# A change to a kernel

A Trainium2 kernel in Tile for eight cores. Each change is traced through the code before it is run; then its result is given, and at the end why.

## The inputs

From the reference program:

~~~python
kernel_name = 'mk_seq_postln_d1_jaxref_r4_31288a'
~~~

The reference program's inputs, by name, type and shape, before any split over the cores:

~~~text
L0_attn_x: bfloat16 [2, 2048, 256]
L0_attn_Wq: bfloat16 [256, 256]
L0_attn_Wk: bfloat16 [256, 256]
L0_attn_Wv: bfloat16 [256, 256]
L0_attn_Wo: bfloat16 [256, 256]
L0_attn_Wqp: bfloat16 [256, 256]
L0_attn_Wkp: bfloat16 [256, 256]
L0_attn_lambda_raw: bfloat16 [16]
L0_ffn_W1: bfloat16 [8, 256, 512]
L0_ffn_b1: bfloat16 [8, 512]
L0_ffn_W3: bfloat16 [8, 256, 512]
L0_ffn_b3: bfloat16 [8, 512]
L0_ffn_W2: bfloat16 [8, 512, 256]
L0_ffn_b2: bfloat16 [8, 256]
L0_ffn_Wg: bfloat16 [256, 8]
L0_ffn_bg: bfloat16 [8]
L0_ffn_Wf: bfloat16 [256, 256]
L0_ffn_bf: bfloat16 [256]
~~~

## The kernel

This version passes the check below.

~~~python
import math
import concourse.bass as bass
import concourse.tile as tile
from concourse import mybir
FP32 = mybir.dt.float32
BF16 = mybir.dt.bfloat16
I32 = mybir.dt.int32
ACT = mybir.ActivationFunctionType
ALU = mybir.AluOpType
AX = mybir.AxisListType
N_CORES = 8
S = 2048
D = 256
NH = 4
NE = 8
HID = 512
SHIFT = 22.0
HEADROOM = 66.0
L_MIN = 1.0e-26
FP16 = mybir.dt.float16
I16 = mybir.dt.int16
AMP_EPS = 1e-6
LN_EPS = 1e-5
GROUPS = [list(range(8))]
LAST = [0]
BLOCKS = [(0, 512), (512, 512), (1024, 512), (1536, 512)]
def input_shard_spec():
    col = (None, ("core_b", "hbm"))
    return {
        "L0_attn_Wq": col,
        "L0_attn_Wk": col,
        "L0_attn_Wv": col,
        "L0_attn_Wqp": col,
        "L0_attn_Wkp": col,
        "L0_attn_lambda_raw": (("core_b", "hbm"),),
    }
MAGIC = 1597463007.0
ONES = 1.0 + 0x3F80 / 2.0**23
def rsqrt_newton(nc, pool, out, var, mul, eps, n, tag):
    v = pool.tile([128, n], FP32, tag="nv" + tag, name="nv" + tag)
    vh = pool.tile([128, n], FP32, tag="nh" + tag, name="nh" + tag)
    y = pool.tile([128, n], FP32, tag="ny" + tag, name="ny" + tag)
    a = pool.tile([128, n], FP32, tag="na" + tag, name="na" + tag)
    nc.vector.tensor_scalar(v[:], var, mul, eps, op0=ALU.mult, op1=ALU.add)
    nc.vector.tensor_scalar(y[:].bitcast(I32), v[:].bitcast(I32), -0.5, MAGIC, op0=ALU.mult, op1=ALU.add)
    nc.vector.tensor_scalar(vh[:], v[:], -0.5, None, op0=ALU.mult)
    for it in range(2):
        dst = out if it == 1 else y[:]
        nc.vector.tensor_tensor(a[:], y[:], y[:], ALU.mult)
        nc.vector.tensor_tensor(a[:], a[:], vh[:], ALU.mult)
        nc.vector.scalar_tensor_tensor(dst, a[:], 1.5, y[:], op0=ALU.add, op1=ALU.mult)
def ln_stats(nc, pool, x, eng, T):
    st = pool.tile([128, 6], FP32, tag="ln_st", name="ln_st")[0:T]
    mv = pool.tile([128, 2], FP32, tag="ln_mv", name="ln_mv")[0:T]
    v = pool.tile([128, 1], FP32, tag="ln_v", name="ln_v")[0:T]
    vh = pool.tile([128, 1], FP32, tag="ln_vh", name="ln_vh")[0:T]
    y = pool.tile([128, 3], FP32, tag="ln_y", name="ln_y")[0:T]
    nc.vector.bn_stats(st, x)
    nc.vector.bn_aggr(mv, st)
    eng.tensor_scalar(v, mv[:, 1:2], LN_EPS, None, op0=ALU.add)
    eng.tensor_scalar(y[:, 0:1].bitcast(I32), v.bitcast(I32), -0.5, MAGIC, op0=ALU.mult, op1=ALU.add)
    eng.tensor_scalar(vh, v, -0.5, None, op0=ALU.mult)
    for i in range(2):
        a = pool.tile([128, 1], FP32, tag=f"ln_a{i}", name="ln_a")[0:T]
        eng.tensor_scalar(a, y[:, i : i + 1], y[:, i : i + 1], vh, op0=ALU.mult, op1=ALU.mult)
        eng.tensor_scalar(y[:, i + 1 : i + 2], a, 1.5, y[:, i : i + 1], op0=ALU.add, op1=ALU.mult)
    return mv[:, 0:1], y[:, 2:3]
def ln_stats_act(nc, pool, x, eps, T):
    st = pool.tile([128, 6], FP32, tag="ln_st", name="ln_st")[0:T]
    mv = pool.tile([128, 2], FP32, tag="ln_mv", name="ln_mv")[0:T]
    sd = pool.tile([128, 1], FP32, tag="ln_v", name="ln_sd")[0:T]
    rs = pool.tile([128, 1], FP32, tag="ln_vh", name="ln_rs")[0:T]
    nc.vector.bn_stats(st, x)
    nc.vector.bn_aggr(mv, st)
    nc.scalar.activation(sd, mv[:, 1:2], ACT.Sqrt, bias=eps[0:T])
    nc.vector.reciprocal(rs, sd)
    return mv[:, 0:1], rs
def kernel(tc, ins, outs):
    ET = mybir.EngineType
    with tc.manual_schedule(engines={ET.PE, ET.Activation, ET.DVE, ET.SP, ET.Pool}):
        _body(tc, ins, outs)
def _body(tc, ins, outs):
    nc = tc.nc
    out = outs[0]
    x = ins["L0_attn_x"]
    pid = nc.sync.partition_id()
    bidx = pid // 4
    ctx_pools = []
    def open_pool(cm):
        p = cm.__enter__()
        ctx_pools.append(cm)
        return p
    const = open_pool(tc.sbuf_pool(name="const", bufs=1))
    feat = open_pool(tc.sbuf_pool(name="feat", bufs=1))
    prep = open_pool(tc.sbuf_pool(name="prep", bufs=1))
    wts = open_pool(tc.sbuf_pool(name="wts", bufs=1))
    work = open_pool(tc.sbuf_pool(name="work", bufs=2))
    psS = open_pool(tc.psum_pool(name="psS", bufs=3))
    psR = open_pool(tc.psum_pool(name="psR", bufs=1))
    late, turn = [False], [0]
    def ring2(shape, dt, name):
        turn[0] ^= 1
        return psR.tile(shape, dt, tag="mo"[turn[0]], name=name)
    def ring(shape, dt, name):
        return ring2(shape, dt, name) if late[0] else psS.tile(shape, dt, tag="S", name=name)
    def kview(a, p=128):
        return a[:, :].rearrange("(c p) n -> p c n", p=p)
    ident = const.tile([128, 128], FP32, name="ident")
    identb = const.tile([128, 128], BF16, name="identb")
    nc.gpsimd.memset(ident[:], 1.0)
    nc.gpsimd.affine_select(
        out=ident[:], in_=ident[:], pattern=[[-1, 128]], compare_op=ALU.is_equal,
        fill=0.0, base=0, channel_multiplier=1,
    )
    nc.scalar.preload_act_table(ACT.Softplus)
    xs = feat.tile([128, 16, D], BF16, tag="xs", name="xs")
    xv = x[bass.ds(bidx, 1), :, :].rearrange("o (n p) d -> p (o n) d", p=128)
    for c in range(4):
        nc.sync.dma_start(out=xs[:, 4 * c : 4 * c + 4, :], in_=xv[:, 4 * c : 4 * c + 4, :])
    wqk = const.tile([128, 2, 128], BF16, name="wqk")
    wph = const.tile([128, 2, 128], BF16, name="wph")
    wv = const.tile([128, 2, 64], BF16, name="wv")
    lamb = const.tile([128, 1], BF16, name="lamb")
    nc.scalar.dma_start(out=wqk[:, :, 0:64], in_=kview(ins["L0_attn_Wq"]))
    nc.scalar.dma_start(out=wqk[:, :, 64:128], in_=kview(ins["L0_attn_Wk"]))
    nc.scalar.dma_start(out=wph[:, :, 0:64], in_=kview(ins["L0_attn_Wqp"]))
    nc.scalar.dma_start(out=wph[:, :, 64:128], in_=kview(ins["L0_attn_Wkp"]))
    nc.scalar.dma_start(out=wv[:], in_=kview(ins["L0_attn_Wv"]))
    for h in range(NH):
        src = ins["L0_attn_lambda_raw"][h : h + 1].unsqueeze(0).broadcast_to([16, 1])
        nc.gpsimd.dma_start(out=lamb[16 * h : 16 * h + 16, :], in_=src)
    idle = prep.tile([128, 512], BF16, tag="an", name="idle")
    nc.vector.memset(idle[:], 0.0)
    for _ in range(8):
        nc.tensor.matmul(
            ring2([128, 512], FP32, "warm")[:], lhsT=idle[:, 0:128], rhs=idle[:], start=True, stop=True
        )
    W13 = wts.tile([128, NE, 4, HID], BF16, name="W13")
    Wr = wts.tile([128, NE, HID], BF16, name="Wr")
    W2 = wts.tile([128, NE, 4, D], BF16, name="W2")
    def load13(e):
        nc.sync.dma_start(out=W13[0:64, e], in_=kview(ins["L0_ffn_W1"][e], 64))
        nc.sync.dma_start(out=W13[64:128, e], in_=kview(ins["L0_ffn_W3"][e], 64))
    def load2(e):
        nc.sync.dma_start(out=W2[:, e], in_=kview(ins["L0_ffn_W2"][e]))
    for lo, n in ((0, "L0_ffn_W1"), (64, "L0_ffn_W3")):
        nc.sync.dma_start(
            out=Wr[lo : lo + 64], in_=ins[n][:, 0, :].unsqueeze(0).broadcast_to([64, NE, HID])
        )
    Wo = wts.tile([128, 2, D], BF16, name="Wo")
    Wf = wts.tile([128, 2, D], BF16, name="Wf")
    Wg = wts.tile([128, 2, NE], BF16, name="Wg")
    Wgr = wts.tile([128, NE], BF16, name="Wgr")
    bg = wts.tile([1, NE], BF16, name="bg")
    Wgf = wts.tile([128, 2, NE], FP32, name="Wgf")
    b2T = wts.tile([128, 2, NE], BF16, name="b2T")
    b2f = wts.tile([NE, D], BF16, name="b2f")
    bfb = wts.tile([128, D], BF16, name="bfb")
    XR = wts.tile([128, len(BLOCKS), D], BF16, name="XR")
    nc.sync.dma_start(out=Wo[:], in_=kview(ins["L0_attn_Wo"]))
    nc.sync.dma_start(out=Wg[:], in_=kview(ins["L0_ffn_Wg"]))
    nc.sync.dma_start(out=Wgr[:], in_=ins["L0_ffn_Wg"][0:1, :].broadcast_to([128, NE]))
    nc.sync.dma_start(out=bg[:], in_=ins["L0_ffn_bg"][:].unsqueeze(0))
    nc.sync.dma_start(out=bfb[:], in_=ins["L0_ffn_bf"][:].unsqueeze(0).broadcast_to([128, D]))
    nc.sync.dma_start(out=Wf[:], in_=kview(ins["L0_ffn_Wf"]))
    with nc.allow_non_contiguous_dma("small bias load"):
        for kc in range(2):
            nc.sync.dma_start(
                out=b2T[:, kc, :], in_=ins["L0_ffn_b2"][:, 128 * kc : 128 * kc + 128].rearrange("e p -> p e")
            )
    def load_rows(blocks):
        for I in blocks:
            q0, W = BLOCKS[I]
            n = W // 8
            for b in range(2):
                xr = x[b, q0 : q0 + W, :].rearrange("(k s a) d -> s a k d", s=8, a=16)
                nc.sync.dma_start(
                    out=XR[n * b : n * b + n, I, :],
                    in_=xr[bass.ds(pid, 1)].rearrange("o a k d -> (o a) k d"),
                )
    for e in range(4):
        load13(e)
    load2(0)
    cw = const.tile([1, 2, 64], FP32, name="cw")
    nc.vector.memset(cw[:, 0], -2.04 / 16)
    nc.vector.memset(cw[:, 1], -0.1275 / 16)
    lneps = const.tile([128, 1], FP32, name="lneps")
    nc.vector.memset(lneps[:], LN_EPS)
    halfpi = const.tile([128, 1], FP32, name="halfpi")
    nc.vector.memset(halfpi[:], math.pi / 2)
    scol = const.tile([128, 1], FP32, name="scol")
    nc.vector.memset(scol[0:64, :], 0.25)
    nc.vector.memset(scol[64:128, :], 1.0)
    lcol = const.tile([128, 1], FP32, name="lcol")
    nc.vector.memset(lcol[64:128, :], 1.0)
    nc.vector.tensor_copy(identb[:], ident[:])
    bo = const.tile([128, 8], BF16, name="bo")
    nc.vector.memset(bo[:], 1.0)
    nc.gpsimd.affine_select(
        out=bo[:], in_=bo[:], pattern=[[-16, 8]], compare_op=ALU.is_ge,
        fill=0.0, base=0, channel_multiplier=1,
    )
    nc.gpsimd.affine_select(
        out=bo[:], in_=bo[:], pattern=[[16, 8]], compare_op=ALU.is_ge,
        fill=0.0, base=15, channel_multiplier=-1,
    )
    F = prep.tile([128, 4, S], BF16, tag="F", name="F")
    SelW = prep.tile([128, 16, 8, 16], BF16, name="SelW")
    nc.vector.memset(SelW[:].rearrange("p k g d -> p (k g d)").bitcast(FP32), ONES)
    nc.gpsimd.affine_select(
        out=SelW[:].rearrange("p k g d -> p (k g) d"), in_=SelW[:].rearrange("p k g d -> p (k g) d"),
        pattern=[[-1, 128], [0, 16]], compare_op=ALU.is_equal, fill=0.0, base=0, channel_multiplier=1,
    )
    V1 = feat.tile([128, 16, NH, 32], BF16, name="v1")
    nc.vector.memset(V1[:].rearrange("p n h d -> p (n h d)").bitcast(FP32), 0.0)
    nc.vector.memset(V1[:, :, :, 0:1], 1.0)
    dmask = const.tile([128, 2, 128], BF16, name="dmask")
    nc.vector.memset(dmask[:], 3.0e38)
    nc.gpsimd.affine_select(
        out=dmask[:], in_=dmask[:], pattern=[[0, 2], [1, 128]], compare_op=ALU.is_ge,
        fill=0.0, base=0, channel_multiplier=-1,
    )
    nc.gpsimd.memset(F[64:128, 3, :].bitcast(FP32), ONES)
    def sub(eng, e, k):
        eng.tensor_tensor(
            W13[:, e, 2 * k : 2 * k + 2], W13[:, e, 2 * k : 2 * k + 2],
            Wr[:, e, :].unsqueeze(1).broadcast_to([128, 2, HID]), ALU.subtract,
        )
    QF = [feat.tile([128, S], BF16, name=f"qf{p}") for p in range(2)]
    KF = [feat.tile([128, S], BF16, name=f"kf{p}") for p in range(2)]
    xT = prep.tile([128, 2, S], BF16, tag="xT", name="xT")
    amp = prep.tile([128, S], BF16, tag="amp", name="amp")
    sq = prep.tile([128, S], BF16, tag="sq", name="sq")
    th = prep.tile([128, S], FP16, tag="th", name="th")
    ab = prep.tile([128, S], FP16, tag="ab", name="ab")
    an = prep.tile([128, S], BF16, tag="an", name="an")
    H = [slice(0, 1024), slice(1024, 2048)]
    C = [slice(512 * c, 512 * c + 512) for c in range(4)]
    def proj(dst, w, c):
        for kc in range(2):
            nc.tensor.matmul(dst, lhsT=w[:, kc, :], rhs=xT[:, kc, C[c]], start=(kc == 0), stop=(kc == 1))
    def xpose(c):
        tp = ring2([128, 2, 4, 128], BF16, "tp")
        for kc in range(2):
            for n in range(4):
                nc.tensor.transpose(tp[:, kc, n, :], xs[:, 4 * c + n, 128 * kc : 128 * kc + 128], identb[:])
        nc.vector.tensor_copy(xT[:, :, C[c]].rearrange("p k (n t) -> p k n t", n=4), tp[:])
    pa = [psS.tile([128, 1024], FP32, tag="S", name="pa") for _ in range(2)]
    def proj_a(c):
        proj(pa[c // 2][:, 512 * (c % 2) : 512 * (c % 2) + 512], wqk, c)
    def proj_b(h):
        t = psS.tile([128, 1024], FP32, tag="S", name="pb")
        for c in range(2):
            proj(t[:, 512 * c : 512 * c + 512], wph, 2 * h + c)
        nc.scalar.activation(th[:, H[h]], t[:], ACT.Tanh)
    def inv_rms():
        ss = ring2([128, 128], FP32, "ss")
        for k in range(16):
            nc.tensor.matmul(
                ss[:, 8 * k : 8 * k + 8], lhsT=sq[:, 128 * k : 128 * k + 128], rhs=bo[:], start=True, stop=True
            )
        rs = prep.tile([128, 128], FP32, name="rs")
        rsqrt_newton(nc, prep, rs[:], ss[:], 1.0 / 16.0, AMP_EPS, 128, "amp")
        return rs
    def spread(rs):
        rTp = ring2([128, 128], FP32, "rTp")
        nc.tensor.transpose(rTp[:], rs[:], ident[:])
        rT = prep.tile([128, 128], BF16, name="rT")
        nc.vector.tensor_copy(rT[:], rTp[:])
        return rT
    def norm_amp(c, rT):
        ps = ring2([128, 4, 128], FP32, "ps")
        for k in range(4):
            nc.tensor.matmul(
                ps[:, k, :], lhsT=SelW[:, 4 * c + k].rearrange("p g d -> p (g d)"), rhs=rT[:],
                start=True, stop=True,
            )
        nc.vector.scalar_tensor_tensor(
            an[:, C[c]], amp[:, C[c]], lcol[:, 0:1], ps[:].rearrange("p k t -> p (k t)"),
            op0=ALU.mult, op1=ALU.mult,
        )
    def values(g):
        tv = ring2([128, 8, 64], FP32, "tv")
        for n in range(8):
            for kc in range(2):
                nc.tensor.matmul(
                    tv[:, n, :], lhsT=xT[:, kc, 128 * (8 * g + n) : 128 * (8 * g + n) + 128],
                    rhs=wv[:, kc, :], start=(kc == 0), stop=(kc == 1),
                )
        nc.vector.tensor_copy(V1[:, 8 * g : 8 * g + 8, :, 1:17], tv[:].rearrange("p n (h d) -> p n h d", h=NH))
    def absval(r):
        nc.vector.tensor_scalar(ab[:, r].bitcast(I16), th[:, r].bitcast(I16), 0x7FFF, None, op0=ALU.bitwise_and)
    PI = 3.1415925
    def sincos(r):
        nc.scalar.activation(sn[:, r], th[:, r], ACT.Sin, scale=PI)
        nc.scalar.activation(cs[:, r], ab[:, r], ACT.Sin, scale=-PI, bias=halfpi[:, 0:1])
    def features(r):
        nc.vector.tensor_tensor(F[:, 2, r], sn[:, r], an[:, r], ALU.mult)
        nc.vector.tensor_tensor(F[:, 1, r], cs[:, r], an[:, r], ALU.mult)
        for p in range(2):
            nc.sync.dma_start(out=KF[p][:, r], in_=F[64 + 32 * p : 96 + 32 * p, :, r])
            nc.sync.dma_start(out=QF[p][:, r], in_=F[32 * p : 32 * p + 32, :, r])
    most = const.tile([128, 2, 2], FP32, name="most")
    norms = const.tile([1, 2, 2], FP32, name="norms")
    over = const.tile([64, 2], BF16, name="over")
    def squares(h):
        sq2 = prep.tile([128, S // 2], BF16, tag="sq", name="sq2")
        nc.gpsimd.tensor_tensor(sq2[:], F[:, 0, H[h]], F[:, 0, H[h]], ALU.mult)
        return sq2
    def row_norms(h, sq2):
        s2 = ring2([128, 64], FP32, "s2")
        for k in range(8):
            nc.tensor.matmul(
                s2[:, 8 * k : 8 * k + 8], lhsT=sq2[:, 128 * k : 128 * k + 128], rhs=bo[:], start=True, stop=True
            )
        nc.vector.tensor_reduce(
            most[:, h], s2[:].rearrange("p (k z g) -> p z k g", k=8, z=2), axis=AX.XY, op=ALU.max
        )
        if h:
            nc.vector.tensor_tensor(most[:, 1], most[:, 1], most[:, 0], ALU.max)
        for z in range(2):
            nc.gpsimd.tensor_reduce(norms[:, h, z : z + 1], most[:, h, z : z + 1], axis=AX.C, op=ALU.max)
    def set_shift(h):
        sb = ring2([64, 1], FP32, "sb")
        for z in range(2):
            nc.tensor.matmul(sb[:], lhsT=cw[:, z], rhs=norms[:, h, z : z + 1], start=(z == 0), stop=(z == 1))
        nc.vector.tensor_scalar(
            over[:, h : h + 1], sb[:], (SHIFT + HEADROOM - 2.5) / 16, 0.0, op0=ALU.add, op1=ALU.min
        )
        nc.gpsimd.tensor_copy(F[0:64, 3, H[h]], over[:, h : h + 1].broadcast_to([64, S // 2]))
    xpose(0)
    xpose(1)
    proj_a(0)
    xpose(2)
    proj_a(1)
    nc.scalar.activation(amp[:, H[0]], pa[0][:], ACT.Softplus)
    xpose(3)
    proj_a(2)
    proj_a(3)
    nc.scalar.activation(amp[:, H[1]], pa[1][:], ACT.Softplus)
    nc.scalar.preload_act_table(ACT.Silu)
    nc.vector.tensor_tensor(sq[:, H[0]], amp[:, H[0]], amp[:, H[0]], ALU.mult)
    nc.vector.tensor_scalar(F[:, 0, H[0]], pa[0][:], scol[:, 0:1], None, op0=ALU.mult)
    nc.vector.tensor_tensor(sq[:, H[1]], amp[:, H[1]], amp[:, H[1]], ALU.mult)
    proj_b(0)
    rs = inv_rms()
    sq2 = squares(0)
    proj_b(1)
    nc.scalar.activation(lcol[0:64, :], lamb[0:64, :], ACT.Tanh)
    sc = feat.tile([128, 2, S], BF16, tag="xs", name="sc")
    sn, cs = sc[:, 0], sc[:, 1]
    absval(H[0])
    absval(H[1])
    rT = spread(rs)
    row_norms(0, sq2)
    nc.vector.tensor_scalar(lcol[0:64, :], lcol[0:64, :], 0.125, None, op0=ALU.mult)
    sincos(C[0])
    sincos(C[1])
    sincos(H[1])
    norm_amp(0, rT)
    set_shift(0)
    features(C[0])
    norm_amp(1, rT)
    nc.vector.tensor_scalar(F[:, 0, H[1]], pa[1][:], scol[:, 0:1], None, op0=ALU.mult)
    sq2 = squares(1)
    features(C[1])
    sub(nc.gpsimd, 1, 0)
    sub(nc.gpsimd, 1, 1)
    nc.scalar.preload_act_table(ACT.Exp)
    values(0)
    w_ready = set()
    full, fused = {}, {}
    def full_rows():
        for tag, lo, n in (("F", 0, 4), ("xT", 4, 2), ("amp", 6, 1), ("an", 7, 1)):
            w = prep.tile([128, n, 2, 2, HID], BF16, tag=tag, name="full" + tag)
            for e in range(lo, lo + n):
                full[e] = w[:, e - lo]
        for e in range(NE):
            for w in range(2):
                for half in range(2):
                    nc.sync.dma_start(
                        out=full[e][64 * half : 64 * half + 64, w],
                        in_=W13[64 * w : 64 * w + 64, e, half::2, :],
                    )
    def bias_rows(e):
        nc.sync.dma_start(out=W13[0:1, e, 0, :], in_=ins["L0_ffn_b1"][e : e + 1, :])
        nc.sync.dma_start(out=W13[64:65, e, 0, :], in_=ins["L0_ffn_b3"][e : e + 1, :])
        w_ready.add(e)
    def weight_prep():
        norm_amp(2, rT)
        norm_amp(3, rT)
        for e in range(1, 4):
            load2(e)
        for e in (4, 5):
            load13(e)
            load2(e)
        yield
        values(1)
        row_norms(1, sq2)
        yield
        yield
        yield
        yield
        set_shift(1)
        yield
        features(H[1])
        load_rows((0,))
        for e in (6, 7):
            load13(e)
            load2(e)
        load_rows((1, 2, 3))
        yield
        nc.vector.tensor_tensor(
            Wgf[:], Wg[:], Wgr[:].unsqueeze(1).broadcast_to([128, 2, NE]), ALU.subtract
        )
        nc.vector.tensor_copy(Wgf[0:1, 0, :], bg[:])
        yield
        fp = ring([NE, D], FP32, "fp")
        for kc in range(2):
            nc.tensor.matmul(fp[:], lhsT=b2T[:, kc, :], rhs=Wf[:, kc, :], start=(kc == 0), stop=(kc == 1))
        nc.vector.tensor_scalar(b2f[:], fp[:], 2.0, None, op0=ALU.mult)
        begin(fuse_out(), False)
        for e in (0, 2, 3, 4, 5, 6, 7):
            for k in range(2):
                yield
                sub(nc.vector if e in (0, 2, 3, 5) else nc.gpsimd, e, k)
                if e > 3:
                    yield
            bias_rows(e)
            if e == 0:
                bias_rows(1)
        full_rows()
    def fuse_out():
        W2f = prep.tile([128, len(LAST), 4, D], BF16, tag="th", name="W2f")
        w2T = prep.tile([128, 2, 4, 128], BF16, tag="ab", name="w2T")
        for i, e in enumerate(LAST):
            yield 2.0
            wp = psR.tile([128, 2, 4, 128], BF16, tag="m", name="wp")
            for kc in range(2):
                for hc in range(4):
                    nc.tensor.transpose(wp[:, kc, hc, :], W2[:, e, hc, 128 * kc : 128 * kc + 128], identb[:])
            nc.vector.tensor_copy(w2T[:], wp[:])
            for half in range(2):
                yield 1.5
                wf = psR.tile([128, 2, D], FP32, tag="m", name="wf")
                for hc in range(2):
                    for kc in range(2):
                        nc.tensor.matmul(
                            wf[:, hc], lhsT=w2T[:, kc, 2 * half + hc, :], rhs=Wf[:, kc, :],
                            start=(kc == 0), stop=(kc == 1),
                        )
                nc.vector.tensor_copy(W2f[:, i, 2 * half : 2 * half + 2], wf[:])
            fused[e] = W2f[:, i]
    state = [dict() for _ in BLOCKS]
    safe, smask = [False], [None]
    def score_unit(I, jb, pairs):
        q0, W = BLOCKS[I]
        n = len(pairs)
        w0 = max(0, 128 * jb - q0)
        Sc = psS.tile([128, 2, n, W], FP32, tag="S", name="Sc")
        for i, p in enumerate(pairs):
            for hh in range(2):
                r = slice(64 * hh, 64 * hh + 64)
                nc.tensor.matmul(
                    Sc[:, hh, i, w0:W], lhsT=KF[p][r, 128 * jb : 128 * jb + 128],
                    rhs=QF[p][r, q0 + w0 : q0 + W], start=True, stop=True,
                )
        P = work.tile([128, 2, n, W], BF16, tag="P", bufs=9, name="P")
        if safe[0] and 128 * jb >= q0:
            d = Sc[:, :, :, w0 : w0 + 128]
            nc.vector.tensor_tensor(
                d, d, smask[0][:].unsqueeze(1).unsqueeze(1).broadcast_to([128, 2, n, 128]), ALU.min
            )
        nc.scalar.activation(P[:, :, :, w0:W], Sc[:, :, :, w0:W], ACT.Exp, bias=0.0 if safe[0] else -SHIFT)
        return (I, jb, pairs, w0, P)
    def mask_unit(u):
        I, jb, pairs, w0, P = u
        if 128 * jb >= BLOCKS[I][0] and not safe[0]:
            d = P[:, :, :, w0 : w0 + 128]
            nc.vector.tensor_tensor(
                d, d, dmask[:, 0, :].unsqueeze(1).unsqueeze(1).broadcast_to([128, 2, len(pairs), 128]), ALU.min
            )
    def value_units(units):
        for I, jb, pairs, w0, P in units:
            q0, W = BLOCKS[I]
            st = state[I]
            if "O" not in st:
                st["O"] = psR.tile([128, W], FP32, tag="o", name="O")
            for i, p in enumerate(pairs):
                for hh in range(2):
                    h = 2 * p + hh
                    nc.tensor.matmul(
                        st["O"][32 * h : 32 * h + 32, w0:W], lhsT=V1[:, jb, h, :], rhs=P[:, hh, i, w0:W],
                        start=(jb == 0), stop=(jb == (q0 + W) // 128 - 1), tile_position=(0, 32 * h),
                    )
    low = const.tile([128, len(BLOCKS)], FP32, name="low")
    lows = const.tile([1, 8], FP32, name="lows")
    flag = const.tile([1, 1], I32, name="flag")
    def share_low():
        nb = len(BLOCKS)
        yield 1.5
        tl = ring([nb, 128], FP32, "tl")
        nc.tensor.transpose(tl[:], low[:], ident[:])
        l4 = work.tile([nb, 1], FP32, tag="sm", name="l4")
        nc.vector.tensor_reduce(l4[:], tl[:], axis=AX.X, op=ALU.min)
        yield 1.2
        t1 = ring([1, nb], FP32, "t1")
        nc.tensor.transpose(t1[:], l4[:], ident[0:nb, 0:nb])
        l1 = work.tile([1, 1], FP32, tag="rg", name="l1")
        nc.vector.tensor_reduce(l1[:], t1[:], axis=AX.X, op=ALU.min)
        yield 1.2
        with tc.collective(replica_groups=GROUPS, shared_outs=[lows[:]], sems=1) as cc:
            (sem,) = cc.sems
            inc = cc.remote_dma_broadcast_einops(
                lows[:].unsqueeze(2), l1[:], remote_sem=sem, repeat="R p f -> S p R f"
            )
            cc.wait_inc(sem, inc, acquire=[lows[:]])
        yield 5.0
        l1a = work.tile([1, 1], FP32, tag="nm", name="l1a")
        nc.vector.tensor_reduce(l1a[:], lows[:], axis=AX.X, op=ALU.min)
        nc.vector.tensor_scalar(flag[:], l1a[:], L_MIN, None, op0=ALU.is_le)
    def subtract_max():
        zero = prep.tile([32, S], BF16, tag="sq", name="zero")
        nc.vector.memset(zero[:], 0.0)
        for p in range(2):
            nc.sync.dma_start(out=QF[p][3::4, :], in_=zero[:])
        NQ = S // 128
        Mx = work.tile([128, NH, NQ], FP32, tag="xn", name="Mx")
        mc = work.tile([128, 4], FP32, tag="x2", name="mc")
        cmask = prep.tile([128, 128], FP32, tag="nvamp", name="cmask")
        smask[0] = prep.tile([128, 128], FP32, tag="nhamp", name="smask")
        nc.gpsimd.memset(smask[0][:], 3.0e38)
        nc.gpsimd.affine_select(
            out=smask[0][:], in_=smask[0][:], pattern=[[1, 128]], compare_op=ALU.is_ge,
            fill=-3.0e38, base=0, channel_multiplier=-1,
        )
        nc.gpsimd.memset(cmask[:], 3.0e38)
        nc.gpsimd.affine_select(
            out=cmask[:], in_=cmask[:], pattern=[[-1, 128]], compare_op=ALU.is_ge,
            fill=-3.0e38, base=0, channel_multiplier=1,
        )
        for h in range(NH):
            r = slice(64 * (h % 2), 64 * (h % 2) + 64)
            Q, K = QF[h // 2], KF[h // 2]
            for i in range(NQ):
                n = 128 * (i + 1)
                nch = (n + 511) // 512
                for c in range(nch):
                    w = min(512, n - 512 * c)
                    Sm = psS.tile([128, 512], FP32, tag="S", name="Sm")
                    nc.tensor.matmul(
                        Sm[:, 0:w], lhsT=Q[r, 128 * i : 128 * i + 128], rhs=K[r, 512 * c : 512 * c + w],
                        start=True, stop=True,
                    )
                    if c == nch - 1:
                        nc.vector.tensor_tensor(Sm[:, w - 128 : w], Sm[:, w - 128 : w], cmask[:], ALU.min)
                    nc.vector.tensor_reduce(mc[:, c : c + 1], Sm[:, 0:w], axis=AX.X, op=ALU.max)
                nc.vector.tensor_reduce(Mx[:, h, i : i + 1], mc[:, 0:nch], axis=AX.X, op=ALU.max)
        tm = ring([NH * NQ, 128], FP32, "tm")
        nc.tensor.transpose(tm[:], Mx[:].rearrange("p h i -> p (h i)"), ident[:])
        neg = work.tile([NH * NQ, 2, 128], BF16, tag="x1", name="neg")
        nc.vector.tensor_scalar(neg[:, 0], tm[:], -1.0, None, op0=ALU.mult)
        nc.vector.scalar_tensor_tensor(neg[:, 1], tm[:], -1.0, neg[:, 0], op0=ALU.mult, op1=ALU.subtract)
        for h in range(NH):
            for k in range(2):
                row = 64 * (h % 2) + 4 * k + 3
                nc.sync.dma_start(out=QF[h // 2][row : row + 1, :], in_=neg[NQ * h : NQ * h + NQ, k, :])
    def chain(I):
        q0, W = BLOCKS[I]
        nb = W // 128
        t = 16 * nb
        T = 2 * t
        st = state[I]
        Osb = work.tile([128, W], FP32, tag="Osb", name="Osb")
        nc.vector.tensor_copy(Osb[:], st["O"][:])
        yield 1.3
        Tp = ring([128, nb, NH, 32], FP32, "T")
        for k in range(nb):
            nc.tensor.transpose(
                Tp[:, k].rearrange("p h d -> p (h d)"), Osb[:, 128 * k : 128 * k + 128], ident[:]
            )
        rl = work.tile([128, nb, NH], FP32, tag="rl", name="rl")
        ls = work.tile([128, nb, NH], FP32, tag="x2", name="ls")
        nc.vector.tensor_scalar(ls[:], Tp[:, :, :, 0], L_MIN, None, op0=ALU.max)
        nc.vector.reciprocal(rl[:], ls[:])
        On = work.tile([128, nb, NH, 16], BF16, tag="On", name="On")
        nc.vector.tensor_tensor(
            On[:], Tp[:, :, :, 1:17], rl[:].unsqueeze(3).broadcast_to([128, nb, NH, 16]), ALU.mult
        )
        if not safe[0]:
            nc.vector.tensor_reduce(low[:, I : I + 1], ls[:], axis=AX.XY, op=ALU.min)
        rec = work.tile([t, 8, 64], BF16, tag="rec", name="rec")
        with tc.collective(replica_groups=GROUPS, shared_outs=[rec[:]], sems=1) as cc:
            (sem,) = cc.sems
            inc = cc.remote_dma_broadcast_einops(
                rec[:], On[:].rearrange("p k h d -> p k (h d)"), remote_sem=sem,
                rearrange="R (S a) b c -> S (a b) R c",
            )
            cc.wait_inc(sem, inc, acquire=[rec[:]])
        if I == len(BLOCKS) - 1 and not safe[0]:
            begin(share_low(), True)
        yield 6.0
        At = ring([128, 2, 2, t], BF16, "At")
        for kc in range(2):
            for b in range(2):
                nc.tensor.transpose(
                    At[:, kc, b, :],
                    rec[:, 4 * b + 2 * kc : 4 * b + 2 * kc + 2, :].rearrange("p r c -> p (r c)"),
                    identb[0:t, 0:t],
                )
        At_s = work.tile([128, 2, T], BF16, tag="At_s", name="At_s")
        nc.vector.tensor_copy(At_s[:].rearrange("p k (b t) -> p k b t", b=2), At[:])
        yield 1.0
        ao = ring([T, D], FP32, "ao")
        for kc in range(2):
            nc.tensor.matmul(ao[:], lhsT=At_s[:, kc, :], rhs=Wo[:, kc, :], start=(kc == 0), stop=(kc == 1))
        x1 = work.tile([T, D], FP32, tag="x1", name="x1")
        nc.vector.tensor_tensor(x1[:], ao[:], XR[0:T, I, :], ALU.add)
        mean, rs = ln_stats(nc, work, x1[:], nc.gpsimd, T)
        yield -3.6
        xn = work.tile([T, D], FP32, tag="xn", name="xn")
        nc.vector.tensor_scalar(xn[:], x1[:], mean, rs, op0=ALU.subtract, op1=ALU.mult)
        nc.vector.memset(xn[:, 0:1], 1.0)
        pairs = not late[0]
        if pairs:
            xm = work.tile([T, 4, 2, 64], BF16, tag="xm", name="xm")
            nc.vector.tensor_copy(
                xm[:], xn[:].rearrange("p (k d) -> p k d", k=4).unsqueeze(2).broadcast_to([T, 4, 2, 64])
            )
        xb = work.tile([T, D], FP32, tag="xb", bufs=3, name="xb")
        nc.gpsimd.tensor_scalar(xb[:], x1[:], mean, rs, op0=ALU.subtract, op1=ALU.mult)
        nc.gpsimd.tensor_add(xb[:], xb[:], bfb[0:T])
        st["xb"] = xb
        yield 1.4
        XX = ring([128, 2, 2, T], FP32, "Xt")
        Xt, Xb = XX[:, 0], XX[:, 1].bitcast(BF16).rearrange("p k (a t) -> p (k a) t", a=2)
        for kc in range(2):
            nc.tensor.transpose(Xt[:, kc, :], xn[:, 128 * kc : 128 * kc + 128], ident[0:T, 0:T])
        if pairs:
            for kc in range(4):
                nc.tensor.transpose(Xb[:, kc, :], xm[:, kc].rearrange("p r d -> p (r d)"), identb[0:T, 0:T])
            xTb = work.tile([128, 4, T], BF16, tag="xTb", name="xTb")
            nc.vector.tensor_copy(xTb[:], Xb)
            st["xTb"] = xTb
        xTf = work.tile([128, 2, T], FP32, tag="xTf", name="xTf")
        nc.vector.tensor_copy(xTf[:], Xt)
        xTn = work.tile([128, 2, T], BF16, tag="xTn", bufs=3, name="xTn")
        nc.gpsimd.tensor_copy(xTn[:], xTf[:])
        st["xTn"] = xTn
        yield 1.6
        yield
        lgp = ring([T, NE], FP32, "lgp")
        for kc in range(2):
            nc.tensor.matmul(lgp[:], lhsT=xTf[:, kc, :], rhs=Wgf[:, kc, :], start=(kc == 0), stop=(kc == 1))
        lg = work.tile([T, NE], FP32, tag="lg", name="lg")
        nc.vector.tensor_copy(lg[:], lgp[:])
        m8 = work.tile([T, 8], FP32, tag="m8", name="m8")
        nc.vector.max(m8[:], lg[:])
        nm = work.tile([T, 1], FP32, tag="nm", name="nm")
        nc.vector.tensor_scalar(nm[:], m8[:, 0:1], -1.0, None, op0=ALU.mult)
        yield -1.0
        ex = work.tile([T, NE], FP32, tag="ex", name="ex")
        sm = work.tile([T, 1], FP32, tag="sm", name="sm")
        nc.scalar.activation(ex[:], lg[:], ACT.Exp, bias=nm[:, 0:1], accum_out=sm[:, 0:1])
        yield -1.0
        rg = work.tile([T, 1], FP32, tag="rg", name="rg")
        nc.vector.reciprocal(rg[:], sm[:])
        gk = work.tile([T, NE], FP32, tag="gk", name="gk")
        nc.vector.scalar_tensor_tensor(gk[:], lg[:], m8[:, 1:2], ex[:], op0=ALU.is_ge, op1=ALU.mult)
        g = work.tile([T, NE], FP32, tag="g", bufs=3, name="g")
        nc.vector.tensor_scalar(g[:], gk[:], rg[:, 0:1], 0.5, op0=ALU.mult, op1=ALU.mult)
        st["g"] = g
        yield 1.2
        gTp = ring([NE, T], FP32, "gTp")
        nc.tensor.transpose(gTp[:], g[:], ident[0:T, 0:T])
        gT = work.tile([NE, T], BF16, tag="gT", bufs=3, name="gT")
        nc.vector.tensor_copy(gT[:], gTp[:])
        st["gT"] = gT
    final = len(BLOCKS) - 1
    items = [(I, e) for I in range(final) for e in range(NE)]
    items += [(final, e) for e in range(NE) if e not in LAST] + [(final, e) for e in LAST]
    todo = list(items)
    def next_item():
        if todo:
            I, e = todo[0]
            if ("xTn" if late[0] else "xTb") in state[I] and e in w_ready:
                todo.pop(0)
                return dict(I=I, e=e, T=BLOCKS[I][1] // 4)
        return None
    def up_proj(it, quarters):
        T, e = it["T"], it["e"]
        if "h1p" not in it:
            h13 = psS.tile([128, 2, 512], FP32, tag="S", name="h13")
            it["h1p"], it["h3p"] = (
                h13[:, i, 0 : 4 * T].rearrange("p (c t) -> p c t", c=4) for i in range(2)
            )
        st = state[it["I"]]
        for hc in quarters:
            cols = slice(128 * hc, 128 * hc + 128)
            if late[0]:
                for w, hp in enumerate((it["h1p"], it["h3p"])):
                    for kc in range(2):
                        nc.tensor.matmul(
                            hp[:, hc], lhsT=full[e][:, w, kc, cols], rhs=st["xTn"][:, kc, :],
                            start=(kc == 0), stop=(kc == 1),
                        )
                continue
            for kc in range(4):
                for lo, hp in ((0, it["h1p"]), (64, it["h3p"])):
                    nc.tensor.matmul(
                        hp[:, hc], lhsT=W13[lo : lo + 64, e, kc, cols],
                        rhs=st["xTb"][lo : lo + 64, kc, :], start=(kc == 0), stop=(kc == 3),
                    )
    def evacuate(it):
        h1s = work.tile([128, 4, it["T"]], BF16, tag="h1s", name="h1s")
        (nc.scalar.copy if late[0] else nc.vector.tensor_copy)(h1s[:], it["h1p"])
        it["h1s"] = h1s
    def product(it):
        z = work.tile([128, 4, it["T"]], BF16, tag="z", bufs=5, name="z")
        nc.vector.tensor_tensor(z[:], it["h1s"][:], it["h3p"], ALU.mult)
        it["z"] = z
    def squash(it):
        t = work.tile([128, 4, it["T"]], BF16, tag="t", bufs=4, name="t")
        nc.scalar.activation(t[:], it["z"][:], ACT.Tanh, scale=0.5)
        it["t"] = t
    def gate_up(it, quick=False):
        hh = work.tile([128, 4, it["T"]], BF16, tag="hh", bufs=5, name="hh")
        if quick:
            nc.vector.scalar_tensor_tensor(hh[:], it["t"][:], 1.0, it["z"][:], op0=ALU.add, op1=ALU.mult)
        else:
            nc.vector.tensor_scalar(it["t"][:], it["t"][:], 1.0, None, op0=ALU.add)
            nc.gpsimd.tensor_tensor(hh[:], it["t"][:], it["z"][:], ALU.mult)
        it["hh"] = hh
    whole = {}
    def halves(it, k):
        c = slice(2 * k, 2 * k + 2)
        if not k:
            for n, bufs in (("h1s", 2), ("z", 5), ("t", 4), ("hh", 5)):
                whole[n] = work.tile([128, 4, it["T"]], BF16, tag=n, bufs=bufs, name=n)
        h1s, z, t, hh = (whole[n][:, c] for n in ("h1s", "z", "t", "hh"))
        nc.scalar.copy(h1s, it["h1p"][:, c])
        nc.vector.tensor_tensor(z, h1s, it["h3p"][:, c], ALU.mult)
        yield
        nc.scalar.activation(t, z, ACT.Tanh, scale=0.5)
        yield
        nc.vector.scalar_tensor_tensor(hh, t, 1.0, z, op0=ALU.add, op1=ALU.mult)
        yield
    def down_proj(it, spare=False, between=None):
        st, d, T = state[it["I"]], it["e"], it["T"]
        fuse = it["I"] == final and d in LAST
        w2 = fused[d] if fuse else W2[:, d]
        if spare:
            y = psS.tile([T, D], FP32, tag="S", name="y")
        else:
            y = ring2([T, D], FP32, "y") if late[0] else psR.tile([T, D], FP32, tag="m", name="y")
        for hc in range(4):
            nc.tensor.matmul(y[:], lhsT=it["hh"][:, hc, :], rhs=w2[:, hc, :], start=(hc == 0), stop=(hc == 3))
        if between:
            between()
        gd = st["g"][:, d : d + 1]
        if fuse:
            nc.vector.scalar_tensor_tensor(st["xb"][:], y[:], gd, st["xb"][:], op0=ALU.mult, op1=ALU.add)
        elif "yacc" not in st:
            st["yacc"] = work.tile([T, D], FP32, tag="yacc", name="yacc")
            nc.vector.tensor_scalar(st["yacc"][:], y[:], gd, None, op0=ALU.mult)
        else:
            nc.vector.scalar_tensor_tensor(st["yacc"][:], y[:], gd, st["yacc"][:], op0=ALU.mult, op1=ALU.add)
        st["n"] = st.get("n", 0) + 1
        if st["n"] == (NE - len(LAST) if it["I"] == final else NE):
            begin(finish(it["I"]), False)
    def finish(I):
        q0, W = BLOCKS[I]
        t = W // 8
        T = 2 * t
        st = state[I]
        yacc, gT = st["yacc"], st["gT"]
        last = I == len(BLOCKS) - 1
        if not last:
            yield 1.2
        spare = (lambda *a: psS.tile(a[0], a[1], tag="S", name=a[2])) if last else ring
        Yt = spare([128, 2, T], FP32, "Yt")
        for kc in range(2):
            nc.tensor.transpose(Yt[:, kc, :], yacc[:, 128 * kc : 128 * kc + 128], ident[0:T, 0:T])
        yT = work.tile([128, 2, T], BF16, tag="yT", name="yT")
        nc.vector.tensor_copy(yT[:], Yt[:])
        yield 0.1 if last else 1.2
        fo = spare([T, D], FP32, "fo")
        nc.tensor.matmul(fo[:], lhsT=gT[:], rhs=b2f[:], start=True, stop=False)
        for kc in range(2):
            nc.tensor.matmul(fo[:], lhsT=yT[:, kc, :], rhs=Wf[:, kc, :], start=False, stop=(kc == 1))
        while last and st["n"] < NE:
            yield 0.1
        x2 = work.tile([T, D], FP32, tag="x2", name="x2")
        nc.vector.tensor_tensor(x2[:], fo[:], st["xb"][:], ALU.add)
        if last:
            mean, rs = ln_stats_act(nc, work, x2[:], lneps, T)
        else:
            mean, rs = ln_stats(nc, work, x2[:], nc.gpsimd, T)
            yield -3.6
        ob = work.tile([T, D], BF16, tag="ob", name="ob")
        nc.vector.tensor_scalar(ob[:], x2[:], mean, rs, op0=ALU.subtract, op1=ALU.mult)
        ev = prep.tile([T, 8, D], BF16, tag="sq", name="ev") if I % 2 else feat.tile([T, 8, D], BF16, tag="xs", name="ev")
        ov = out[:, q0 : q0 + W, :].rearrange("b (k s a) d -> b a k s d", s=8, a=16)
        half = [slice(t * b, t * b + t) for b in range(2)]
        if last:
            with tc.collective(replica_groups=GROUPS, shared_outs=[ev[:]], sems=2) as cc:
                inc = [
                    cc.remote_dma_broadcast_einops(ev[r], ob[r], remote_sem=sem, repeat="R p f -> S p R f")
                    for r, sem in zip(half, cc.sems)
                ]
                for b, r in enumerate(half):
                    cc.wait_inc(cc.sems[b], inc[b], acquire=[ev[r]])
                    nc.sync.dma_start(out=ov[b], in_=ev[r])
            return
        with tc.collective(replica_groups=GROUPS, shared_outs=[ev[:]], sems=1) as cc:
            (sem,) = cc.sems
            inc = cc.remote_dma_broadcast_einops(ev[:], ob[:], remote_sem=sem, repeat="R p f -> S p R f")
            cc.wait_inc(sem, inc, acquire=[ev[:]])
        for b in range(2):
            nc.sync.dma_start(out=ov[b], in_=ev[half[b]])
    chains = [weight_prep()]
    clock, due, calm, free = [0.0], {}, set(), set()
    def advance(dt=0.0, every=True):
        clock[0] += dt
        for c in list(chains):
            if (every or c not in calm or c in free) and (c not in due or due[c] <= clock[0]):
                wait = next(c, "end")
                if wait == "end":
                    chains.remove(c)
                else:
                    due[c] = clock[0] + abs(wait or 0.9)
                    (free.add if wait and wait < 0 else free.discard)(c)
    def begin(c, rush):
        chains.append(c)
        if not rush:
            calm.add(c)
    units = []
    for I, (q0, W) in enumerate(BLOCKS):
        u = [
            (I, jb, pairs)
            for jb in range((q0 + W) // 128)
            for pairs in ([(0,), (1,)] if W == 512 else [(0, 1)])
        ]
        units.append([u[i : i + 4] for i in range(0, len(u), 4)])
    steps = [st for u in units for st in u]
    def attend():
        late[0] = False
        prev_units = []
        unmasked = []
        flight = []
        ahead = score_unit(*steps[0][0])
        for k, step in enumerate(steps + [[]]):
            cur = next_item() if step and len(flight) < 4 else None
            for f in flight:
                f["age"] += 1
            done = []
            n = len(step)
            for i, u in enumerate(step):
                done.append(score_unit(*u) if i else ahead)
                if i == min(1, n - 1):
                    while unmasked and any(unmasked[0] is p for p in prev_units):
                        mask_unit(unmasked.pop(0))
                if cur and i == min(1, n - 1):
                    up_proj(cur, range(4))
                    evacuate(cur)
                    product(cur)
                for f in flight:
                    if f["age"] == 1 and i == min(1, n - 1):
                        squash(f)
                    if f["age"] == 1 and i == min(2, n - 1):
                        gate_up(f)
                I, jb = u[0], u[1]
                q0, W = BLOCKS[I]
                busy = 0.1 + 0.95 * (W - max(0, 128 * jb - q0)) / 512 * len(u[2]) * W / 512
                advance(busy + (0.6 if cur and i == min(1, n - 1) else 0.0), False)
                unmasked.append(done[-1])
                if len(unmasked) > 2:
                    mask_unit(unmasked.pop(0))
            while unmasked and any(unmasked[0] is u for u in prev_units):
                mask_unit(unmasked.pop(0))
            value_units(prev_units)
            clock[0] += 0.6
            if k + 1 < len(steps):
                ahead = score_unit(*steps[k + 1][0])
            if prev_units and (not step or step[0][0] != prev_units[0][0]):
                begin(chain(prev_units[0][0]), prev_units[0][0] == 0)
            if flight and flight[0]["age"] >= 2 and step and "g" in state[flight[0]["I"]]:
                down_proj(flight.pop(0))
            if step:
                advance()
            if cur:
                cur["age"] = 0
                flight.append(cur)
            prev_units = done
        late[0] = True
        for f in flight:
            if "t" not in f:
                squash(f)
                gate_up(f)
            f["age"] += 1
        while True:
            it = next_item()
            if it is None and todo:
                advance(0.55)
                if flight and "hh" in flight[0] and flight[0]["age"] >= 4 and "g" in state[flight[0]["I"]]:
                    down_proj(flight.pop(0))
                for f in flight:
                    f["age"] += 1
                continue
            if not todo:
                break
            up_proj(it, (0, 1))
            advance(0.55)
            up_proj(it, (2, 3))
            evacuate(it)
            for f in flight:
                f["age"] += 1
                if "t" not in f:
                    squash(f)
            product(it)
            it["age"] = 1
            for f in flight:
                if "hh" not in f:
                    gate_up(f, quick=len(todo) < 3)
            advance(0.55)
            flight.append(it)
            f = flight[0]
            if f["age"] >= 4 - (len(todo) < 2) and "g" in state[f["I"]]:
                flight.pop(0)
                down_proj(f)
            advance(0.55)
        up_proj(it, (0, 1))
        for f in flight:
            if "t" not in f:
                squash(f)
        second = dict(it)
        del second["h1p"]
        up_proj(second, (2, 3))
        advance(0.55)
        for f in flight:
            if "hh" not in f:
                gate_up(f)
        parts = [halves(it, 0), halves(second, 1)]
        for stage in range(2):
            for part in parts:
                next(part)
            if stage == 0:
                down_proj(flight.pop(0))
        while len(flight) > 1:
            down_proj(flight.pop(0))
        nc.scalar.preload_act_table(ACT.Sqrt)
        for part in parts:
            next(part)
        it["hh"] = whole["hh"]
        for f in flight:
            down_proj(f, True)
        flight.clear()
        down_proj(it, True, lambda: advance(0.55))
        while chains:
            advance(0.55)
    attend()
    again = nc.values_load(flag[0:1, 0:1], min_val=0, max_val=1)
    with tc.If(again != 0):
        subtract_max()
        safe[0] = True
        for st in state:
            st.clear()
        todo.extend(items)
        attend()
    for cm in reversed(ctx_pools):
        cm.__exit__(None, None, None)
~~~

## The check

Each version is built for the chip and then run in the instruction-level simulator with its race detector on. The run must end, and the outputs must be finite and agree with the reference within bounds. A version can fail by a data race, a semaphore race, a deadlock, NaN or inf, wrong values, a read of memory that it has not written, or a refusal by the build. The simulator fills memory that was never written with NaN and refuses most reads of bytes that still belong to an earlier tile. Tile gives a tile its slot at its first write; tiles of one tag take their slots in the order in which the code first writes them, while other ready work may be reordered; a deadlock over slots is found when the kernel is built.

## Change 1, to the kernel above

~~~diff
--- before.py
+++ after.py
@@ -453,45 +453,54 @@
             fused[e] = W2f[:, i]
     state = [dict() for _ in BLOCKS]
     safe, smask = [False], [None]
-    def score_unit(I, jb, pairs):
+    def unit_pieces(I):
         q0, W = BLOCKS[I]
-        n = len(pairs)
-        w0 = max(0, 128 * jb - q0)
-        Sc = psS.tile([128, 2, n, W], FP32, tag="S", name="Sc")
-        for i, p in enumerate(pairs):
+        j = q0 // 128
+        us = [[(jb, p, 0, 0)] for jb in range(j + 1) for p in range(2)]
+        us += [[(j + 1, p, 128, 0), (j + 3, p, 384, 384)] for p in range(2)]
+        us.append([(j + 2, 0, 256, 0), (j + 2, 1, 256, 256)])
+        return [(I, u) for u in us]
+    def diagonal(T, I, pieces):
+        if 128 * pieces[0][0] < BLOCKS[I][0]:
+            return None
+        return T[:].rearrange("p h (b c) -> p h b c", c=128)[:, :, 0 : 4 : pieces[-1][3] // 128 or 4, :]
+    def score_unit(I, pieces):
+        q0, W = BLOCKS[I]
+        Sc = psS.tile([128, 2, W], FP32, tag="S", name="Sc")
+        for jb, p, w0, c in pieces:
             for hh in range(2):
                 r = slice(64 * hh, 64 * hh + 64)
                 nc.tensor.matmul(
-                    Sc[:, hh, i, w0:W], lhsT=KF[p][r, 128 * jb : 128 * jb + 128],
+                    Sc[:, hh, c : c + W - w0], lhsT=KF[p][r, 128 * jb : 128 * jb + 128],
                     rhs=QF[p][r, q0 + w0 : q0 + W], start=True, stop=True,
                 )
-        P = work.tile([128, 2, n, W], BF16, tag="P", bufs=9, name="P")
-        if safe[0] and 128 * jb >= q0:
-            d = Sc[:, :, :, w0 : w0 + 128]
+        P = work.tile([128, 2, W], BF16, tag="P", bufs=9, name="P")
+        d = diagonal(Sc, I, pieces)
+        if safe[0] and d is not None:
             nc.vector.tensor_tensor(
-                d, d, smask[0][:].unsqueeze(1).unsqueeze(1).broadcast_to([128, 2, n, 128]), ALU.min
-            )
-        nc.scalar.activation(P[:, :, :, w0:W], Sc[:, :, :, w0:W], ACT.Exp, bias=0.0 if safe[0] else -SHIFT)
-        return (I, jb, pairs, w0, P)
+                d, d, smask[0][:].unsqueeze(1).unsqueeze(1).broadcast_to([128, 2, len(pieces), 128]), ALU.min
+            )
+        nc.scalar.activation(P[:], Sc[:], ACT.Exp, bias=0.0 if safe[0] else -SHIFT)
+        return (I, pieces, P)
     def mask_unit(u):
-        I, jb, pairs, w0, P = u
-        if 128 * jb >= BLOCKS[I][0] and not safe[0]:
-            d = P[:, :, :, w0 : w0 + 128]
+        I, pieces, P = u
+        d = diagonal(P, I, pieces)
+        if not safe[0] and d is not None:
             nc.vector.tensor_tensor(
-                d, d, dmask[:, 0, :].unsqueeze(1).unsqueeze(1).broadcast_to([128, 2, len(pairs), 128]), ALU.min
+                d, d, dmask[:, 0, :].unsqueeze(1).unsqueeze(1).broadcast_to([128, 2, len(pieces), 128]), ALU.min
             )
     def value_units(units):
-        for I, jb, pairs, w0, P in units:
+        for I, pieces, P in units:
             q0, W = BLOCKS[I]
             st = state[I]
             if "O" not in st:
                 st["O"] = psR.tile([128, W], FP32, tag="o", name="O")
-            for i, p in enumerate(pairs):
+            for jb, p, w0, c in pieces:
                 for hh in range(2):
                     h = 2 * p + hh
                     nc.tensor.matmul(
-                        st["O"][32 * h : 32 * h + 32, w0:W], lhsT=V1[:, jb, h, :], rhs=P[:, hh, i, w0:W],
-                        start=(jb == 0), stop=(jb == (q0 + W) // 128 - 1), tile_position=(0, 32 * h),
+                        st["O"][32 * h : 32 * h + 32, w0:W], lhsT=V1[:, jb, h, :], rhs=P[:, hh, c : c + W - w0],
+                        start=(jb == 0), stop=(jb == q0 // 128 + 2), tile_position=(0, 32 * h),
                     )
     low = const.tile([128, len(BLOCKS)], FP32, name="low")
     lows = const.tile([1, 8], FP32, name="lows")
@@ -835,13 +844,10 @@
         if not rush:
             calm.add(c)
     units = []
-    for I, (q0, W) in enumerate(BLOCKS):
-        u = [
-            (I, jb, pairs)
-            for jb in range((q0 + W) // 128)
-            for pairs in ([(0,), (1,)] if W == 512 else [(0, 1)])
-        ]
-        units.append([u[i : i + 4] for i in range(0, len(u), 4)])
+    for I in range(len(BLOCKS)):
+        u = unit_pieces(I)
+        n = -(-len(u) // 4)
+        units.append([u[len(u) * i // n : len(u) * (i + 1) // n] for i in range(n)])
     steps = [st for u in units for st in u]
     def attend():
         late[0] = False
@@ -869,9 +875,7 @@
                         squash(f)
                     if f["age"] == 1 and i == min(2, n - 1):
                         gate_up(f)
-                I, jb = u[0], u[1]
-                q0, W = BLOCKS[I]
-                busy = 0.1 + 0.95 * (W - max(0, 128 * jb - q0)) / 512 * len(u[2]) * W / 512
+                busy = 1.05
                 advance(busy + (0.6 if cur and i == min(1, n - 1) else 0.0), False)
                 unmasked.append(done[-1])
                 if len(unmasked) > 2:
~~~

### Trace

1. Hunks in the diff's order.
- `unit_pieces(I)` is new. It lists units of pieces `(jb, p, w0, c)`, where `c` is the column offset inside the tile.
- `diagonal` is new. It is a strided view of the diagonal 128-column blocks of `Sc` or `P`.
- `score_unit` now takes `(I, pieces)`. `Sc` is [128,2,512] fp32 on psS tag "S", `P` is [128,2,512] bf16 on tag "P" with 9 buffers, and the Exp covers the whole tile.
- `mask_unit` and `value_units` unpack `(I, pieces, P)`. The stop condition becomes `jb == q0 // 128 + 2`.
- The step builder splits units evenly, and `busy` becomes 1.05.

2. Are all columns of `Sc` written before the full Exp? A piece `(jb,p,0,0)` writes 0:512. The pair `(j+1,p,128,0),(j+3,p,384,384)` writes 0:384 and 384:512. The pair `(j+2,0,256,0),(j+2,1,256,256)` writes 0:256 and 256:512. Every unit fills 512 columns in both `hh`, so nothing unwritten is read.

3. PSUM rules for `Sc`. Each `hh` is 512 fp32, one 2 KiB bank. Two pieces now share a bank, each with `start=True`. The Trainium skill's PSUM page says that `first_mm` clears bits, not data, over the bank. Each piece is one matmul, so the first piece's numbers survive. Row tiles follow `r = slice(64 * hh, ...)`, and `hh` also picks the bank, so different row tiles never write one bank here. No collision arises.

4. The diagonal view. The step is `pieces[-1][3] // 128 or 4`: c=0 gives 4 (block 0 only), c=384 gives 3 (blocks 0 and 3), c=256 gives 2 (blocks 0 and 2). The counts 1, 2, 2 equal `len(pieces)`. A strided slice must round its count up; `QF[p][3::4, :]` against a 32-row `zero` already needs 125/4 to become 32. Block 0 of piece `j+1` meets query block `j+1`, and block 3 is the start of piece `j+3`, so each is a true diagonal. Off-diagonal units have `128 * pieces[0][0] < q0` and return None.

5. Is the mask operand legal? With two pieces `d` has three real free dims, [512,2], [384 or 256,2], [1,128]; before, the unit dim made it two. The DVE page describes `s3s3d3_tt` as three 3-D patterns, and the partition is carried apart, so three fit. In the `safe` branch only `Sc` is in PSUM, while `smask` is in SBUF: one PSUM tensor input.

6. Accumulation into `O`. Per head the order is jb 0..j over all 512 columns, then j+1 on 128:512, j+3 on 384:512, j+2 on 256:512. `start=(jb == 0)` is always a full-width piece (for I=0, jb=0 has w0=0), so the bits of all columns are set before partial pieces add. The `stop` falls on j+2, the last issued for both pairs. All key blocks j..j+3 appear once per head; the sum is only reordered.

7. Steps. Units are 2j+5: 5, 13, 21, 29. Split into 2, 4, 6, 8 steps: 2,3 / 3,3,3,4 / 3,4,3,4,3,4 / 3,4,3,4,4,3,4,4. That is 20 steps with none above 4, so `P` needs at most 4+4+1 = 9. `score_unit(*u)` gets a two-tuple, and `step[0][0]` is still I.

8. Does the shifted clock make a reader precede its writer? `weight_prep` waits 0.9 between calls and each unit advances at least 1.05, so it makes one call per unit. At k=0 the clock is 1.05 and 2.10: calls 1 and 2 (`norm_amp(2)`, `norm_amp(3)`, then `values(1)`, `row_norms(1)`). At k=1: 3.75, 4.80, 5.85, calls 3 to 5. At k=2: 7.5 `set_shift(1)`, 8.55 `features(H[1])`, 9.6 `Wgf`. The first score of block 2 is the `ahead` at the end of k=5. The writer is three steps earlier.

9. `ring2` alternates "m" and "o", and `O` holds "o" from k=1. Could a `ring2` tile on "o" fall inside O's life? Counting: warm 8, xpose 12, `ss` 13, `rTp` 14, `s2` 15, `ps` 16, `sb` 17, `ps` 18, `tv` 19. Odd counts take "o". Then `norm_amp(2)` 20 m, `norm_amp(3)` 21 o, `values(1)` 22 m, `row_norms(1)` 23 o, `set_shift(1)` 24 m. Counts 21 and 23 come in step 0, before the first `value_units` with units at k=1. Count 24 is issued while O is open, but on "m". No slot cycle.

10. Weights. Call 11 (`w_ready` 0 and 1) lands at 13.35 in k=3; call 31, which ends in `full_rows()`, lands in k=9. `late` begins after k=20, so `full[e]` exists by then.

11. Two-buffer tiles across chains. chain(0) starts at 10.2 (k=2) and runs T at 12.3, At 18.75, ao 19.8, xn 23.55, Xt 25.65 in k=6; `g` comes at 31.05 in k=7. Items of block 0 go out at k=7..14, with their down projections at k=9..16. chain(1) sets `xTb` at the end of k=11 (51.15). chain(2) begins at k=12 and sets the third `xTb` at the end of k=18 (85.8), four steps after the last block 0 `up_proj`. Its slot is free in PE order.

12. Three-buffer tiles. `finish(0)` starts at k=16, does `fo` at 85.8 and `ob` at 89.55 in k=19. chain(3) starts only after k=20, so the fourth `xb`, `g`, `gT` and `xTn` find the block 0 slots done. Block 1 has items e=0..4 issued at k=15..19; the other 19 go through the late loop, whose `next_item` waits when a chain lags. chain(3)'s `Osb` copy comes at the first late `advance`, before any late `down_proj` takes "o". With at most 4 in `flight`, `z`, `t` and `hh` fit.

13. Masks before values. `unmasked` still drains every member of `prev_units` by identity ahead of `value_units`, and both tuple layouts match their unpacking.

14. Weighing. No fault was found. The riskiest new access is the packed second piece in one bank with its strided mask; writes to disjoint full columns and `0 : 4 : pieces[-1][3] // 128 or 4` close it. The remaining doubt is the hand-run schedule of shared slots under the new clock. The forecast is a pass.

Verdict before the run: it passes the check (chance of passing: 88 in 100).

### Result

The version deadlocked.

~~~text
concourse.bass_interp.DeadlockException: Deadlock detected!
Tile lgp_2046 (needed by I-2047, InstMatmult from kernel.py::663) is waiting for a slot of tag 'o' of pool 'psR' (bufs=1); all of that tag's slots are held by O_1427.
If the tiles on a line above must be live at the same time, raise bufs= for their tag or give some of them another tag.
Core 0, ins I-2048, InstMatmult from kernel.py::663 deadlocked waiting for instruction I-2047, InstMatmult from kernel.py::663 to start in instruction I-2048
Core 0, ins I-2050, InstTensorCopy from kernel.py::665 deadlocked waiting for instruction I-2048, InstMatmult from kernel.py::663 to complete in instruction I-2050
Core 0, ins I-2052, InstMax from kernel.py::667 deadlocked waiting for instruction I-2050, InstTensorCopy from kernel.py::665 to complete in instruction I-2052
Core 0, ins I-2054, InstTensorScalarPtr from kernel.py::669 deadlocked waiting for instruction I-2052, InstMax from kernel.py::667 to complete in instruction I-2054
Core 0, ins I-2056, InstTensorCopy from kernel.py::584 deadlocked waiting for instruction I-2054, InstTensorScalarPtr from kernel.py::669 to start in instruction I-2056
Core 0, ins I-2057, InstMatmult from kernel.py::712 deadlocked waiting for instruction I-2048, InstMatmult from kernel.py::663 to start in instruction I-2057
Core 0, ins I-2058, InstMatmult from kernel.py::712 deadlocked waiting for instruction I-2057, InstMatmult from kernel.py::712 to start in instruction I-2058
Core 0, ins I-2059, InstMatmult from kernel.py::712 deadlocked waiting for instruction I-2058, InstMatmult from kernel.py::712 to start in instruction I-2059
Core 0, ins I-2060, InstMatmult from kernel.py::712 deadlocked waiting for instruction I-2059, InstMat
~~~

## Trying a fix

`lgp_2046` waits for the one "o" slot of `psR`, held by `O_1427`. That `O` is block 3's; its last reader is the `Osb` copy, I-2056 at line 584, queued on Vector behind I-2050, I-2052 and I-2054, which need `lgp`. `busy = 1.05` with the new step split sets it off. chain(2) does `Xt` at 85.8, passes 91.2 at the end of k=19 and is due at 92.1. chain(3) begins at k=20, clock 91.8, where nothing advances. The first late `advance(0.55)`, at 92.35, runs chain(2) first; step 9's count makes `lgp` the 25th `ring2` tile, so "o". A repair must issue the `Osb` copy before any late `ring2` call. Advancing while `late[0]` is False does so for every parity, in both `attend` passes. The message is cut after its last InstMat.

~~~diff
--- before.py
+++ after.py
@@ -897,4 +897,5 @@
                 flight.append(cur)
             prev_units = done
+        advance()
         late[0] = True
         for f in flight:
~~~

The added `advance()` runs chain(3) up to its first yield, so the copy out of `O` stands before `lgp` in the Vector queue. Any other chain due there still draws from `psS`. Every later `ring2` tile is read right after its matmuls, so "m" and "o" turn freely. The copy adds no tile and stays behind the last value matmuls. chain(3) moves about half a unit earlier; a fault hidden in the late slots or in the second pass is the remaining risk. Chance of passing: 84 in 100.

The patched version passed the check.

The run confirms that issuing the `Osb` copy before the switch clears the build's deadlock; the patched version was not run on a chip. The patch cures the fault and keeps the whole change. It gives up the old place of that copy, one `advance` later. The cause's "before any late `ring2` call" asks too much: only a tile on "o" competes with `O`. `set_shift(1)` draws its `ring2` tile with `O` open and stays on "m" by parity alone, which the patch leaves as it is.

## Why change 1 failed

`psR` has `bufs=1`, and Tile gives a tile its slot at its first write. The next "o" tile therefore needs the held tile's last reader, which must not stand behind the new tile's own readers in an in-order queue.

Before the change `lgp` came while `late[0]` was False, on `psS`. Four units in k=17 left room for `xn` after the third and `Xt` at the step's end, hence `lgp` at k=19. Three units leave 0.6 of the 1.4.

On a chip. The build stops while the instructions are being ordered, so no program exists and nothing reaches a chip.

The trace in hindsight. Step 12 went wrong as a check of the slots, though the sentence it rests on holds: "chain(3)'s `Osb` copy comes at the first late `advance`, before any late `down_proj` takes "o"". It weighed only `down_proj` as a late taker of "o". The older chains run earlier in the same `advance`, and `return ring2(shape, dt, name) if late[0]` sends their tiles to "m" and "o" too.

Step 9 had the count, 24, but stopped at "No slot cycle" for the early phase and did not assign the next call. Step 10 covered only the weights, and step 11 followed `chain(2)` just to the end of k=18. Two stages more, with the order of `for c in list(chains)`, would have shown the cycle. The claim about the third `xTb` is not contradicted. Step 14's ranking put the packed bank first, while the slots under the new clock were only a "remaining doubt". The patched version keeps the packed pieces and the strided mask of steps 2 to 7, and it passes.

To carry over. When a change alters step lengths that drive interleaved generators, recompute which stage each live generator has reached where an allocator switches pools. Then check, in list order, that the held slot's last reader is not queued behind work that waits for the next tile of that tag.
